# A change to a kernel

A Trainium2 kernel in raw Bass. Each change is traced through the code before it is run; then its result is given, and at the end why.

## The inputs

From the reference program:

~~~python
kernel_name = 'mk_adaln_d1_jaxref_r8_2db6c0'
_drawn_inputs = setup_inputs
def setup_inputs(seed: int=0):
    np.random.seed(seed)
    _w = jnp.asarray
    def _L0_attn_setup():
        import jax, jax.numpy as jnp
        import numpy as np
        BH = 32
        BW = 32
        key = jax.random.key(seed)
        k1, k2, k3, k4 = jax.random.split(key, 4)
        B, S, K, N = (2, 256, 512, 512)
        data = jax.random.normal(k1, (B, S, K), dtype=jnp.float32)
        weight = jax.random.normal(k2, (N, K), dtype=jnp.float32) * 0.02
        bias = jax.random.normal(k3, (N,), dtype=jnp.float32) * 0.02
        Nb, Kb = (N // BH, K // BW)
        block_on = jax.random.uniform(k4, (Nb, Kb)) < 0.3
        mask = jnp.repeat(jnp.repeat(block_on, BH, axis=0), BW, axis=1).astype(jnp.int32)
        return {'data': data, 'mask': mask, 'weight': weight, 'bias': bias}
    _L0_attn_in = _L0_attn_setup()
    def _L0_ffn_setup():
        import jax, jax.numpy as jnp
        import numpy as np
        DIM = 512
        HID = 1376
        R = 16
        SCALING = 32.0 / 16.0
        def _lora_linear(x, w, a, b):
            base = jnp.einsum('bsd,od->bso', x, w)
            low = jnp.einsum('bsr,or->bso', jnp.einsum('bsd,rd->bsr', x, a), b)
            return base + low * SCALING
        key = jax.random.key(seed)
        ks = jax.random.split(key, 10)
        s_in = 1.0 / np.sqrt(DIM)
        s_hid = 1.0 / np.sqrt(HID)
        return {'x': jax.random.normal(ks[0], (4, 256, DIM), jnp.float32), 'w1': jax.random.normal(ks[1], (HID, DIM), jnp.float32) * s_in, 'w3': jax.random.normal(ks[2], (HID, DIM), jnp.float32) * s_in, 'w2': jax.random.normal(ks[3], (DIM, HID), jnp.float32) * s_hid, 'lora_A1': jax.random.normal(ks[4], (R, DIM), jnp.float32) * s_in, 'lora_B1': jax.random.normal(ks[5], (HID, R), jnp.float32) * 0.02, 'lora_A3': jax.random.normal(ks[6], (R, DIM), jnp.float32) * s_in, 'lora_B3': jax.random.normal(ks[7], (HID, R), jnp.float32) * 0.02, 'lora_A2': jax.random.normal(ks[8], (R, HID), jnp.float32) * s_hid, 'lora_B2': jax.random.normal(ks[9], (DIM, R), jnp.float32) * 0.02}
    _L0_ffn_in = _L0_ffn_setup()
    _L0_c = _w((lambda *s: np.random.randn(*s).astype(np.float32) * 0.05)(2, 512))
    _L0_wmod = _w((lambda *s: np.random.randn(*s).astype(np.float32) * 0.05)(512, 6 * 512) * 512 ** (-0.5))
    _d = {'L0_attn_data': _L0_attn_in['data'], 'L0_attn_mask': _L0_attn_in['mask'], 'L0_attn_weight': _L0_attn_in['weight'], 'L0_attn_bias': _L0_attn_in['bias'], 'L0_ffn_w1': _L0_ffn_in['w1'], 'L0_ffn_w3': _L0_ffn_in['w3'], 'L0_ffn_w2': _L0_ffn_in['w2'], 'L0_ffn_lora_A1': _L0_ffn_in['lora_A1'], 'L0_ffn_lora_B1': _L0_ffn_in['lora_B1'], 'L0_ffn_lora_A3': _L0_ffn_in['lora_A3'], 'L0_ffn_lora_B3': _L0_ffn_in['lora_B3'], 'L0_ffn_lora_A2': _L0_ffn_in['lora_A2'], 'L0_ffn_lora_B2': _L0_ffn_in['lora_B2'], 'L0_c': _L0_c, 'L0_wmod': _L0_wmod}
    _x0 = _d['L0_attn_data']
    _d['L0_attn_data'] = jax.random.normal(jax.random.fold_in(jax.random.key(seed), 1), (2, 512, 512), dtype=_x0.dtype)
    del _x0
    return _d
def setup_inputs(seed=0):
    import zlib
    import numpy as np
    out = dict(_drawn_inputs(seed))
    spreads = {}
    factors = {'L0_attn_bias': 8.0}
    for name, (base, spread) in spreads.items():
        noise = np.random.default_rng([zlib.crc32(name.encode()), seed]).standard_normal(out[name].shape)
        drawn = base * np.exp(spread * noise) if base else spread * noise
        out[name] = jnp.asarray(drawn.astype(out[name].dtype))
    for name, factor in factors.items():
        out[name] = (out[name] * factor).astype(out[name].dtype)
    return out
~~~

## The kernel

This version passes the check below. Parts that the changes do not touch are left out, as marked.

~~~python
from contextlib import ExitStack
import numpy as np
import concourse.bass as bass
from concourse import mybir
P = 128
ALU = mybir.AluOpType
ACT = mybir.ActivationFunctionType
AX = mybir.AxisListType
F32 = mybir.dt.float32
F32R = mybir.dt.float32r
I32 = mybir.dt.int32
B, S, D, HID, R = 2, 512, 512, 1376, 16
BLOCK = 32
SCALING = 32.0 / 16.0
EPS = 1e-05
GATE_MIN = 0.25
KT = D // P
T = S // P
TILES = B * T
NORMS = 2 * TILES
HT = -(-HID // P)
# ... lines 22 to 31 stand in the diff
LORA_CUTS = [(LORA_B13, LORA_A13), (LORA_A13, LORA_A2), (LORA_A2, LORA_B2), (LORA_B2, LORA_COLS)]
BLOCK_ONES, KEEP_B, KEEP_A, KEEP_BIAS = 0, P, P + 1, P + 2
# ... lines 34 to 53 stand in the diff
    wmod_rows = wmod.rearrange("(k p) n -> p k n", p=P)
    with ExitStack() as ctx:
        def sb(name, shape, dt=F32, at=ctx):
            return at.enter_context(nc.sbuf_tensor(name, shape, dt))
        def sem(name):
            return ctx.enter_context(nc.semaphore(name))
        xt = sb("xt", [P, B, T, D])
        ht_hi = [sb(f"ht_hi{b}", [P, KT, S], F32R) for b in range(B)]
        ht_lo = [sb(f"ht_lo{b}", [P, KT, S], F32R) for b in range(B)]
        work = sb("work", [P, WORK, D])
        raw = sb("raw", [P, SLOTS, D])
        g = sb("g", [P, S])
        g_hi = [sb(f"g_hi{n}", [P, S], F32R) for n in range(2)]
# ... lines 67 to 78 stand in the diff
        rstd = sb("rstd", [P, NORMS])
        minus_half = sb("minus_half", [P, 1])
        def weight_tiles(js, at):
            for j in js:
                for n in range(2):
                    up_hi[n].append(sb(f"w{n}_hi{j}", [P, KT, WIDTH[j]], F32R, at))
                    up_lo[n].append(sb(f"w{n}_lo{j}", [P, KT, WIDTH[j]], F32R, at))
                down_hi.append(sb(f"w2_hi{j}", [P, D], F32R, at))
                down_lo.append(sb(f"w2_lo{j}", [P, D], F32R, at))
# ... lines 88 to 125 stand in the diff
        parts_ready = sem("parts_ready")
        mask_summed = sem("mask_summed")
        mask_out = sem("mask_out")
        block_on_ready = sem("block_on_ready")
        wa_masked = sem("wa_masked")
# ... lines 131 to 143 stand in the diff
        exponent_ready = sem("exponent_ready")
        variance_ready = sem("variance_ready")
        rstd_ready = sem("rstd_ready")
        normed = sem("normed")
        turned = sem("turned")
        h_ready = sem("h_ready")
        h_high_ready = sem("h_high_ready")
        h_low_ready = sem("h_low_ready")
        attn_out = sem("attn_out")
        attn_gated = sem("attn_gated")
        x1_ready = sem("x1_ready")
# ... lines 155 to 164 left out
        down_out = sem("down_out")
        down_gated = sem("down_gated")
# ... lines 167 to 175 stand in the diff
        def weight_parts(r):
            j, n = divmod(r, 3)
            if n < 2:
                src = raw[:, r % SLOTS, 0:KT * WIDTH[j]].rearrange("p (k n) -> p k n", k=KT)
                return src, up_hi[n][j][:], up_lo[n][j][:]
            return raw[0:WIDTH[j], r % SLOTS], down_hi[j][0:WIDTH[j]], down_lo[j][0:WIDTH[j]]
        def tile_of(i):
            return (i % TILES) // T, i % T
        block = ctx.enter_context(nc.Block())
# ... lines 185 to 197 stand in the diff
                    sp.wait_ge(w_ready, r - SLOTS + 1)
                sp.dma_start(raw[:, r % SLOTS], ffn[r]).then_inc(raw_loaded[r % SLOTS], 16)
            for n in range(TILES):
                sp.wait_ge(x2_ready, n + 1)
                sp.dma_start(out_rows[n // T, :, n % T], xt[:, n // T, n % T]).then_inc(stored, 16)
# ... lines 203 to 208 stand in the diff
                pool.wait_ge(moments_ready, i + 1)
                nc.gpsimd.tensor_scalar(var_eps[:, i:i + 1], moments[:, i, 1:2], EPS, None,
                                        ALU.add).then_inc(variance_ready, 1)
                pool.wait_ge(variance_ready, i + 1)
                nc.gpsimd.tensor_tensor(rstd[:, i:i + 1], var_eps[:, i:i + 1], minus_half[:],
                                        ALU.pow).then_inc(rstd_ready, 1)
            def low(i):
                b, t = tile_of(i)
                pool.wait_ge(h_high_ready, i + 1)
# ... lines 218 to 281 stand in the diff
                if i >= TILES:
                    act.wait_ge(attn_out, T * (b + 1))
                nc.scalar.activation(ht_hi[b][:, :, t * P:(t + 1) * P],
                                     work[:, i % WORK].rearrange("p (k s) -> p k s", k=KT),
                                     ACT.Copy).then_inc(h_high_ready, 1)
            def weight_high(r):
# ... lines 288 to 307 stand in the diff
                more = s + 2 < HT
                if more:
                    weight_high(3 * (s + 2))
# ... lines 311 to 313 left out
                nc.scalar.activation(g[0:w], up_a[0:w], ACT.Silu).then_inc(silu_ready, 1)
                if more:
                    weight_high(3 * (s + 2) + 1)
                act.wait_ge(g_ready, s + 1)
# ... lines 318 to 325 stand in the diff
                b, t = tile_of(i)
                if i < TILES:
                    dve.wait_ge(x_loaded[b], 16)
                else:
                    dve.wait_ge(x1_ready, i - TILES + 1)
                if i >= 2:
                    dve.wait_ge(moments_ready, i - 1)
                nc.vector.bn_stats(stats[:, i % 2], xt[:, b, t]).then_inc(stats_ready, 1)
                dve.wait_ge(stats_ready, i + 1)
                nc.vector.bn_aggr(moments[:, i], stats[:, i % 2]).then_inc(moments_ready, 1)
            def norm(i):
                b, t = tile_of(i)
                dve.wait_ge(rstd_ready, i + 1)
                if i >= WORK:
# ... lines 340 to 390 stand in the diff
                cols = D if r % 3 == 2 else KT * WIDTH[r // 3]
                dve.wait_ge(raw_loaded[r % SLOTS], 16 * (r // SLOTS + 1))
                dve.wait_ge(merge_out, r + 1)
                w = raw[0:rows, r % SLOTS, 0:cols]
                nc.vector.scalar_tensor_tensor(w, side[SIDE[("merge", r)] % 2][0:rows, 0:cols], SCALING, w,
                                               ALU.mult, ALU.add).then_inc(merged, 1)
            def weight_low(r):
                src, high, low = weight_parts(r)
                dve.wait_ge(w_high_ready, r + 1)
                nc.vector.tensor_tensor(low, src, f32(high), ALU.subtract).then_inc(w_ready, 1)
# ... lines 401 to 414 stand in the diff
            moment(2)
# ... lines 416 to 425 stand in the diff
            dve.wait_ge(mask_out, 1)
# ... lines 427 to 497 stand in the diff
                    weight_low(3 * (s + 2) - 1)
                if more:
                    merge(3 * (s + 2) + 1)
                    weight_low(3 * (s + 2))
                dve.wait_ge(silu_ready, s + 1)
                dve.wait_ge(h3_out, s + 1)
                nc.vector.tensor_tensor(g[0:w], up_b[0:w], g[0:w], ALU.mult).then_inc(g_ready, 1)
                if more:
                    merge(3 * (s + 2) + 2)
                    weight_low(3 * (s + 2) + 1)
# ... lines 508 to 520 stand in the diff
            for n in range(T, TILES):
                down_end(n)
        @block.tensor
        def _(pe):
            def free_side(job):
# ... lines 526 to 532 stand in the diff
                pe.wait_ge(normed, i + 1)
                for k in range(KT):
                    last = nc.tensor.transpose(dst[:, k * P:(k + 1) * P], work[:, i % WORK, k * P:(k + 1) * P],
# ... lines 536 to 569 stand in the diff
                w = WIDTH[j]
                dst = free_side(("merge", r))
                if n < 2:
                    rows = slice(n * RANKS, (n + 1) * RANKS)
                    for k in range(KT):
                        last = nc.tensor.matmul(dst[:, k * w:(k + 1) * w],
                                                parts[rows, LORA_A13 + k * P:LORA_A13 + (k + 1) * P],
                                                parts[rows, LORA_B13 + j * P:LORA_B13 + j * P + w],
                                                start=True, stop=True)
                else:
                    rows = slice((j % 2) * RANKS, (j % 2 + 1) * RANKS)
                    at = LORA_A2 + (j // 2) * P
                    last = nc.tensor.matmul(dst[0:w], parts[rows, at:at + w], parts[rows, LORA_B2:LORA_B2 + D],
                                            start=True, stop=True)
                last.then_inc(merge_out, 1)
            def up(s, n, dst, signal):
                b, j = divmod(s, HT)
                w = WIDTH[j]
                pe.wait_ge(w_ready, 3 * j + n + 1)
                for k in range(KT):
                    nc.tensor.matmul(dst[0:w], up_hi[n][j][:, k], ht_hi[b][:, k], start=(k == 0), stop=False)
                    nc.tensor.matmul(dst[0:w], up_hi[n][j][:, k], ht_lo[b][:, k], start=False, stop=False)
                    last = nc.tensor.matmul(dst[0:w], up_lo[n][j][:, k], ht_hi[b][:, k], start=False,
                                            stop=(k == KT - 1))
                last.then_inc(signal, 1)
            def down(s, t):
                b, j = divmod(s, HT)
                w = WIDTH[j]
# ... lines 598 to 607 stand in the diff
                last = nc.tensor.matmul(acc[t][:], lo, down_hi[j][0:w], start=False, stop=(j == HT - 1))
# ... lines 609 to 654 stand in the diff
                    pe.wait_ge(h_low_ready, NORMS)
                if more:
                    merge(3 * (s + 2))
                if s:
                    pe.wait_ge(silu_ready, s)
                up(s, 0, up_a, h1_out)
                if more:
                    merge(3 * (s + 2) + 1)
                if s:
                    pe.wait_ge(g_ready, s)
                up(s, 1, up_b, h3_out)
                if more:
                    merge(3 * (s + 2) + 2)
# ... lines 668 to 677 stand in the diff
    def by_feature(m):
        return m.reshape(KT, P, -1).transpose(1, 0, 2)
    ffn = np.zeros((3 * HT, P, D), np.float32)
    for j, w in enumerate(WIDTH):
        for n, up in enumerate((w1, w3)):
# ... lines 683 to 687 left out
    for n, (a, b) in enumerate(((a1, b1), (a3, b3))):
        rows = slice(n * RANKS, (n + 1) * RANKS)
# ... lines 690 to 692 left out
    for j, w in enumerate(WIDTH):
        at = LORA_A2 + (j // 2) * P
# ... lines 695 to 701 left out
    return {
# ... lines 703 to 705 left out
        "bias": np.tile(bias, (2, 1)),
# ... lines 707 to 730 left out
~~~

## The check

Each version is built for the chip and then run in the instruction-level simulator with its race detector on. The run must end, and the outputs must be finite and agree with the reference within bounds. A version can fail by a data race, a semaphore race, a deadlock, NaN or inf, wrong values, a read of memory that it has not written, or a refusal by the build. The simulator fills memory that was never written with NaN and refuses most reads of bytes that still belong to an earlier tile. The race detector takes semaphore waits and drains, with what follows from them, as order. Queue order serves between TensorE's matmuls and transposes, except in the row-tile case below; on another engine it does not order a compute instruction's write after an earlier compute instruction's read, whatever the distance. It also counts as data races, when nothing orders them, two engines on one PSUM bank and 32-partition quadrant, reads included; two matmuls from different row tiles of one tiling mode into one bank and quadrant; and two Pool instructions in which different Q7 cores both read or both write the same 16 partitions, the cores being counted from each operand's start partition. A wait on an engine's compute instruction covers its earlier compute instructions. Most reads of SBUF or PSUM bytes last written under another tensor's name are refused, padding included.

## Change 1, to the kernel above

~~~diff
--- before.py
+++ after.py
@@ -22,10 +22,15 @@
 WIDTH = [min(P, HID - j * P) for j in range(HT)]
 NB = D // BLOCK
 SLOTS = 5
-WORK = 3
+WORK = 4
 EARLY_TILES = 2
 RANKS = 4 * R
-SHIFT_A, SCALE_A, GATE_A, SHIFT_F, SCALE_F, GATE_F = (n * KT for n in range(6))
+SHIFT_A, SCALE_A, GATE_A, SHIFT_F, SCALE_F, GATE_F = range(6)
+QUAD = 32
+BOTH = 0
+MOD_PASSES = [[(SHIFT_A, BOTH), (SCALE_A, BOTH)],
+              [(GATE_A, 1), (GATE_A, 2), (GATE_F, 1), (GATE_F, 2)],
+              [(SHIFT_F, BOTH), (SCALE_F, BOTH)]]
 A2_COLS = -(-HT // 2) * P
 LORA_B13, LORA_A13, LORA_A2, LORA_B2 = 0, HID, HID + D, HID + D + A2_COLS
 LORA_COLS = LORA_B2 + D
@@ -34,20 +39,21 @@
 CONST_COLS = P + 3
 MERGES = [("merge", r) for r in range(3 * HT)]
 def side_jobs():
-    jobs = [("mask", 0), ("mod", 0), ("mod", 1), ("gate", 0), ("gate", 1)]
-    jobs += [("norm", i) for i in (4, 5, 6, 7)] + [("mod", 2)]
-    jobs += [("norm", 8), ("norm", 9), MERGES[0], ("norm", 10), MERGES[1], MERGES[2], ("norm", 11)]
-    jobs += MERGES[3:6]
-    for j in range(HT):
-        jobs += MERGES[3 * (j + 2):3 * (j + 3)]
-        if j < T:
-            jobs.append(("norm", NORMS - T + j))
-        elif j < T + B:
-            jobs.append(("gate", B + j - T))
+    def norm(i):
+        return ("norm", i)
+    def attn(a):
+        return ("attn", a)
+    jobs = [("mod", 0), ("cols", 0), ("mask", 0), ("mod", 1), norm(4), norm(5), ("mod", 2), norm(6), ("cols", 1),
+            norm(7), attn(4), norm(8), attn(5), norm(9), MERGES[0], norm(10), MERGES[1], norm(11), *MERGES[2:6]]
+    for s in range(HT):
+        jobs += MERGES[3 * (s + 2):3 * (s + 3)]
+        if s < 2:
+            jobs.append(attn(T + 2 + s))
+        elif s < 2 + T:
+            jobs.append(norm(NORMS - T + s - 2))
     return jobs
 SIDE_JOBS = side_jobs()
 SIDE = {job: n for n, job in enumerate(SIDE_JOBS)}
-MOD_PARTS = [(SHIFT_A, 2 * KT), (GATE_A, KT), (SHIFT_F, 3 * KT)]
 def build(nc, x, mask, weight, bias, ffn, lora, c, wmod, identity, consts, out):
     x_rows = x.rearrange("(b p t) d -> b p t d", b=B, p=P)
     out_rows = out.rearrange("b (p t) d -> b p t d", p=P)
@@ -67,12 +73,8 @@
         g_lo = [sb(f"g_lo{n}", [P, S], F32R) for n in range(2)]
         gate_row = sb("gate_row", [P, B, D])
         parts = sb("parts", [P, LORA_COLS], F32R)
-        ident = sb("ident", [P, P])
-        mod = sb("mod", [P, 6 * KT, B])
-        one_plus = sb("one_plus", [P, 2 * KT, B])
-        gates = sb("gates", [P, 2 * KT, B])
-        gate_sign = sb("gate_sign", [P, KT, B])
-        gate_size = sb("gate_size", [P, KT, B])
+        shift = sb("shift", [P, 2, KT, B])
+        one_plus = sb("one_plus", [P, 2, KT, B])
         stats = sb("stats", [P, 2, 6])
         moments = sb("moments", [P, NORMS, 2])
         var_eps = sb("var_eps", [P, NORMS])
@@ -88,38 +90,38 @@
         up_hi, up_lo, down_hi, down_lo = [[], []], [[], []], [], []
         weight_tiles(range(EARLY_TILES), ctx)
         with ExitStack() as early:
-            const = sb("const", [P, CONST_COLS], at=early)
-            wmod_sb = sb("wmod_sb", [P, KT, 6 * D], at=early)
             mask_sb = sb("mask_sb", [P, KT, D], I32, at=early)
             wa = sb("wa", [P, KT, D], at=early)
-            wa_hi = sb("wa_hi", [P, KT, D], F32R, at=early)
-            wa_lo = sb("wa_lo", [P, KT, D], F32R, at=early)
+            wmod_sb = sb("wmod_sb", [P, KT, 6 * D], at=early)
             lora_raw = sb("lora_raw", [P, LORA_COLS], at=early)
+            const = sb("const", [P, CONST_COLS], at=early)
             mask_part = sb("mask_part", [P, KT * NB], at=early)
             block_on = sb("block_on", [P, KT * NB], at=early)
             ct = sb("ct", [P, KT, B], at=early)
-            silu_c = sb("silu_c", [P, KT, B], at=early)
+            silu_c = sb("silu_c", [P, KT, 1 + B, QUAD], at=early)
+            mod_rows = sb("mod_rows", [2 * QUAD, D], at=early)
+            gated = sb("gated", [P, D], at=early)
             bias_raw = sb("bias_raw", [2, D], at=early)
+            wa_hi = [sb(f"wa_hi{k}", [P, D], F32R, at=early) for k in range(KT)]
+            wa_lo = [sb(f"wa_lo{k}", [P, D], F32R, at=early) for k in range(KT)]
+            gates = sb("gates", [P, D], at=early)
+            ident = sb("ident", [P, P], at=early)
             bias_parts = sb("bias_parts", [2, D], F32R, at=early)
             ones = sb("ones", [2, P], F32R, at=early)
-            ones_f = sb("ones_f", [2, P], at=early)
         weight_tiles(range(EARLY_TILES, HT), ctx)
         acc = [ctx.enter_context(nc.psum_tensor(f"acc{t}", [P, D], F32)) for t in range(T)]
         up_a = ctx.enter_context(nc.psum_tensor("up_a", [P, S], F32))
         up_b = ctx.enter_context(nc.psum_tensor("up_b", [P, S], F32))
         side = [ctx.enter_context(nc.psum_tensor(f"side{n}", [P, 512], F32)) for n in range(2)]
-        attn_bank = [*acc, up_a, up_b, acc[0], acc[1]]
         c_loaded = sem("c_loaded")
         const_loaded = sem("const_loaded")
         ident_loaded = sem("ident_loaded")
         bias_loaded = sem("bias_loaded")
         mask_loaded = sem("mask_loaded")
-        wa_loaded = sem("wa_loaded")
         lora_loaded = sem("lora_loaded")
         silu_c_ready = sem("silu_c_ready")
         bias_high_ready = sem("bias_high_ready")
         bias_ready = sem("bias_ready")
-        ones_set = sem("ones_set")
         ones_ready = sem("ones_ready")
         parts_high_ready = sem("parts_high_ready")
         parts_kept = sem("parts_kept")
@@ -131,13 +133,13 @@
         wa_high_ready = sem("wa_high_ready")
         wa_ready = sem("wa_ready")
         mod_out = sem("mod_out")
-        mod_copied = sem("mod_copied")
-        mod_ready = sem("mod_ready")
+        gates_ready = sem("gates_ready")
+        cols_ready = sem("cols_ready")
+        cols_out = sem("cols_out")
+        gate_rows_read = sem("gate_rows_read")
+        mod_rows_ready = sem("mod_rows_ready")
+        silu_c_cleared = sem("silu_c_cleared")
         gate_sign_ready = sem("gate_sign_ready")
-        gate_size_ready = sem("gate_size_ready")
-        gate_ready = sem("gate_ready")
-        gate_spread = sem("gate_spread")
-        gate_out = sem("gate_out")
         gate_row_ready = sem("gate_row_ready")
         stats_ready = sem("stats_ready")
         moments_ready = sem("moments_ready")
@@ -167,9 +169,11 @@
         x2_ready = sem("x2_ready")
         stored = sem("stored")
         x_loaded = [sem(f"x_loaded{b}") for b in range(B)]
-        wmod_loaded = [sem(f"wmod_loaded{n}") for n in range(len(MOD_PARTS))]
+        wmod_a_loaded = [sem(f"wmod_a_loaded{k}") for k in range(KT)]
+        wmod_loaded = {n: sem(f"wmod_loaded{n}") for n in (GATE_A, GATE_F, SHIFT_F, SCALE_F)}
+        wa_loaded = [sem(f"wa_loaded{k}") for k in range(KT)]
         raw_loaded = [sem(f"raw_loaded{n}") for n in range(SLOTS)]
-        side_read = {"mask": block_on_ready, "mod": mod_copied, "gate": gate_row_ready, "norm": h_ready,
+        side_read = {"mask": block_on_ready, "cols": cols_ready, "norm": h_ready, "attn": attn_gated,
                      "merge": merged}
         def f32(ap):
             return ap.bitcast(F32)
@@ -185,13 +189,19 @@
         @block.sync
         def _(sp):
             sp.dma_start(xt[:, 0], x_rows[0]).then_inc(x_loaded[0], 16)
+            for k in range(KT):
+                sp.dma_start(wmod_sb[:, k, 0:2 * D], wmod_rows[:, k, 0:2 * D]).then_inc(wmod_a_loaded[k], 16)
             sp.dma_start(mask_sb[:], mask).then_inc(mask_loaded, 16)
-            sp.dma_start(wa[:], weight).then_inc(wa_loaded, 16)
-            for n, (first, count) in enumerate(MOD_PARTS):
-                cols = slice(first * P, (first + count) * P)
+            for k in range(KT):
+                sp.dma_start(wa[:, k], weight[:, k]).then_inc(wa_loaded[k], 16)
+            def load_vector(n):
+                cols = slice(n * D, (n + 1) * D)
                 sp.dma_start(wmod_sb[:, :, cols], wmod_rows[:, :, cols]).then_inc(wmod_loaded[n], 16)
-                if n == 1:
-                    sp.dma_start(xt[:, 1], x_rows[1]).then_inc(x_loaded[1], 16)
+            load_vector(GATE_A)
+            load_vector(GATE_F)
+            sp.dma_start(xt[:, 1], x_rows[1]).then_inc(x_loaded[1], 16)
+            load_vector(SHIFT_F)
+            load_vector(SCALE_F)
             sp.dma_start(lora_raw[:], lora).then_inc(lora_loaded, 16)
             for r in range(3 * HT):
                 if r >= SLOTS:
@@ -203,6 +213,7 @@
             sp.wait_ge(stored, 16 * TILES)
         @block.gpsimd
         def _(pool):
+            nc.gpsimd.memset(silu_c[:], 0.0).then_inc(silu_c_cleared, 1)
             nc.gpsimd.memset(minus_half[:], -0.5).then_inc(exponent_ready, 1)
             pool.wait_ge(exponent_ready, 1)
             def root(i):
@@ -218,64 +229,69 @@
                 nc.gpsimd.tensor_tensor(
                     ht_lo[b][:, :, t * P:(t + 1) * P], work[:, i % WORK].rearrange("p (k s) -> p k s", k=KT),
                     f32(ht_hi[b][:, :, t * P:(t + 1) * P]), ALU.subtract).then_inc(h_low_ready, 1)
-            def spread(n):
-                kind, b = divmod(n, B)
-                pool.wait_ge(gate_ready, kind + 1)
-                if kind:
-                    pool.wait_ge(attn_gated, T * (b + 1))
-                nc.gpsimd.tensor_copy(gate_row[:, b].rearrange("p (k m) -> p k m", k=KT),
-                                      gates[:, kind * KT:(kind + 1) * KT, b:b + 1].broadcast_to([P, KT, P])
-                                      ).then_inc(gate_spread, 1)
-            for i in range(WORK):
+            def gate_rows(n):
+                pool.wait_ge(gates_ready, 1)
+                pool.wait_ge(h_low_ready, T if n < B else TILES + T)
+                if n >= B:
+                    pool.wait_ge(attn_gated, T * (n - B + 1))
+                nc.gpsimd.partition_broadcast(gate_row[:, n % B], gates[n * QUAD:n * QUAD + 1]
+                                              ).then_inc(gate_row_ready, 1)
+                pool.wait_ge(gate_row_ready, n + 1)
+            for i in range(T):
                 root(i)
-            low(0)
-            root(3)
-            low(1)
-            low(2)
-            low(3)
+            for i in range(T):
+                low(i)
+            gate_rows(0)
+            gate_rows(1)
             root(4)
             root(5)
-            spread(0)
-            spread(1)
+            root(6)
             low(4)
-            root(6)
+            root(7)
+            root(8)
             low(5)
-            root(7)
+            root(9)
             low(6)
-            low(7)
-            root(8)
-            root(9)
-            low(8)
             root(10)
-            low(9)
-            for n, (lo, hi) in enumerate(LORA_CUTS):
-                keep = KEEP_A if n in (1, 2) else KEEP_B
-                pool.wait_ge(parts_high_ready, n + 1)
-                nc.gpsimd.tensor_scalar(parts[:, lo:hi], f32(parts[:, lo:hi]), const[:, keep:keep + 1], None,
-                                        ALU.mult).then_inc(parts_kept, 1)
-                pool.wait_ge(parts_kept, n + 1)
-                nc.gpsimd.tensor_tensor(parts[:, lo:hi], f32(parts[:, lo:hi]), lora_raw[:, lo:hi],
-                                        ALU.add).then_inc(parts_ready, 1)
             root(11)
-            low(10)
-            low(11)
+            for i in range(7, 12):
+                low(i)
             for i in range(TILES + T, NORMS):
                 root(i)
+            pool.wait_ge(rstd_ready, NORMS)
+            gate_rows(2)
+            gate_rows(3)
+            for i in range(TILES + T, NORMS):
                 low(i)
-            spread(2)
-            spread(3)
         @block.scalar
         def _(act):
             act.dma_start(ct[:], c).then_inc(c_loaded, 16)
+            act.dma_start(ident[:], identity).then_inc(ident_loaded, 16)
             act.dma_start(const[:], consts).then_inc(const_loaded, 16)
-            act.dma_start(ident[:], identity).then_inc(ident_loaded, 16)
             act.dma_start(bias_raw[:], bias).then_inc(bias_loaded, 16)
             act.wait_ge(c_loaded, 16)
-            nc.scalar.activation(silu_c[:], ct[:], ACT.Silu).then_inc(silu_c_ready, 1)
+            act.wait_ge(silu_c_cleared, 1)
+            nc.scalar.activation(silu_c[:, :, BOTH, 0:B], ct[:], ACT.Silu).then_inc(silu_c_ready, 1)
+            nc.scalar.activation(silu_c[:, :, 1:1 + B, 0], ct[:], ACT.Silu).then_inc(silu_c_ready, 1)
             act.wait_ge(bias_loaded, 16)
             nc.scalar.activation(bias_parts[:], bias_raw[:], ACT.Copy).then_inc(bias_high_ready, 1)
-            act.wait_ge(wa_masked, 1)
-            nc.scalar.activation(wa_hi[:], wa[:], ACT.Copy).then_inc(wa_high_ready, 1)
+            def modulation(n):
+                act.wait_ge(mod_out, 2 * n + 1)
+                if n:
+                    act.wait_ge(cols_out, n)
+                nc.scalar.activation(mod_rows[:], side[SIDE[("mod", 2 * n)] % 2][0:2 * QUAD], ACT.Copy
+                                     ).then_inc(mod_rows_ready, 1)
+            def modulate(i):
+                b, t = tile_of(i)
+                second = i // TILES
+                act.wait_ge(turned, i + 1)
+                act.wait_ge(cols_ready, second + 1)
+                src = side[SIDE[("norm", i)] % 2] if i >= T else acc[i]
+                for k in range(KT):
+                    last = nc.scalar.activation(
+                        work[:, i % WORK, k * P:(k + 1) * P], src[:, k * P:(k + 1) * P], ACT.Identity,
+                        bias=shift[:, second, k, b:b + 1], scale=one_plus[:, second, k, b:b + 1])
+                last.then_inc(h_ready, 1)
             def high(i):
                 b, t = tile_of(i)
                 act.wait_ge(h_ready, i + 1)
@@ -288,20 +304,42 @@
                 act.wait_ge(merged, r + 1)
                 src, dst, _ = weight_parts(r)
                 nc.scalar.activation(dst, src, ACT.Copy).then_inc(w_high_ready, 1)
-            for i in range(T):
+            modulation(0)
+            for i in range(2):
+                modulate(i)
                 high(i)
-            for i in range(T, TILES + 2):
+            for k in range(KT):
+                act.wait_ge(wa_masked, k + 1)
+                nc.scalar.activation(wa_hi[k][:], wa[:, k], ACT.Copy).then_inc(wa_high_ready, 1)
+            for i in range(2, T):
+                modulate(i)
                 high(i)
-                if i == TILES - 1:
-                    act.wait_ge(lora_loaded, 16)
-                    for lo, hi in LORA_CUTS:
-                        nc.scalar.activation(parts[:, lo:hi], lora_raw[:, lo:hi], ACT.Copy).then_inc(parts_high_ready, 1)
+            act.wait_ge(mod_out, 2)
+            src = side[SIDE[("mod", 1)] % 2]
+            nc.scalar.activation(gated[:], src[:], ACT.Copy).then_inc(gate_rows_read, 1)
+            nc.scalar.activation(g[:], src[:], ACT.Abs, scale=2.0).then_inc(gate_rows_read, 1)
+            modulate(4)
+            high(4)
+            modulate(5)
+            high(5)
+            modulation(1)
+            modulate(6)
+            high(6)
+            modulate(7)
+            high(7)
+            act.wait_ge(lora_loaded, 16)
+            for lo, hi in LORA_CUTS:
+                nc.scalar.activation(parts[:, lo:hi], lora_raw[:, lo:hi], ACT.Copy).then_inc(parts_high_ready, 1)
+            for i in (8, 9):
+                modulate(i)
+                high(i)
             weight_high(0)
+            modulate(10)
             high(10)
             weight_high(1)
-            weight_high(2)
+            modulate(11)
             high(11)
-            for r in range(3, 6):
+            for r in range(2, 6):
                 weight_high(r)
             for s in range(B * HT):
                 w = WIDTH[s % HT]
@@ -318,8 +356,9 @@
                 nc.scalar.activation(g_hi[s % 2][0:w], g[0:w], ACT.Copy).then_inc(g_high_ready, 1)
                 if more:
                     weight_high(3 * (s + 2) + 2)
-                if s < T:
-                    high(TILES + T + s)
+                if 2 <= s < 2 + T:
+                    modulate(TILES + T + s - 2)
+                    high(TILES + T + s - 2)
         @block.vector
         def _(dve):
             def moment(i):
@@ -340,51 +379,22 @@
                     dve.wait_ge(h_low_ready, i - WORK + 1)
                 nc.vector.tensor_scalar(work[:, i % WORK], xt[:, b, t], moments[:, i, 0:1], rstd[:, i:i + 1],
                                         ALU.subtract, ALU.mult).then_inc(normed, 1)
-            def modulate(i):
-                b, t = tile_of(i)
-                second = i // TILES
-                dve.wait_ge(turned, i + 1)
-                src = side[SIDE[("norm", i)] % 2] if i >= T else acc[i]
-                for k in range(KT):
-                    last = nc.vector.tensor_scalar(
-                        work[:, i % WORK, k * P:(k + 1) * P], src[:, k * P:(k + 1) * P],
-                        one_plus[:, KT * second + k, b:b + 1],
-                        mod[:, (SHIFT_F if second else SHIFT_A) + k, b:b + 1], ALU.mult, ALU.add)
-                last.then_inc(h_ready, 1)
-            def modulation(n):
-                first, count = MOD_PARTS[n]
-                dve.wait_ge(mod_out, n + 1)
-                nc.vector.tensor_copy(mod[:, first:first + count].rearrange("p n b -> p (n b)"),
-                                      side[SIDE[("mod", n)] % 2][:, 0:count * B]).then_inc(mod_copied, 1)
-                dve.wait_ge(mod_copied, n + 1)
-            def scale_plus_one(first, n):
-                nc.vector.tensor_scalar(one_plus[:, n * KT:(n + 1) * KT], mod[:, first:first + KT], 1.0, None,
-                                        ALU.add).then_inc(mod_ready, 1)
-                dve.wait_ge(mod_ready, n + 1)
-            def gate(first, n):
-                src = mod[:, first:first + KT]
-                nc.vector.tensor_scalar(gate_sign[:], src, 0.0, 2.0, ALU.is_ge, ALU.mult).then_inc(gate_sign_ready, 1)
-                nc.vector.scalar_tensor_tensor(gate_size[:], src, -1.0, src, ALU.mult, ALU.max
-                                               ).then_inc(gate_size_ready, 1)
-                dve.wait_ge(gate_size_ready, 2 * n + 1)
-                nc.vector.tensor_scalar(gate_size[:], gate_size[:], GATE_MIN, None, ALU.max
-                                        ).then_inc(gate_size_ready, 1)
-                dve.wait_ge(gate_sign_ready, n + 1)
-                dve.wait_ge(gate_size_ready, 2 * n + 2)
-                nc.vector.scalar_tensor_tensor(gates[:, n * KT:(n + 1) * KT], gate_sign[:], -1.0, gate_size[:],
-                                               ALU.add, ALU.mult).then_inc(gate_ready, 1)
-            def gate_rows(n):
-                dve.wait_ge(gate_out, n + 1)
-                nc.vector.tensor_copy(gate_row[:, n % B], side[SIDE[("gate", n)] % 2][:]).then_inc(gate_row_ready, 1)
-                dve.wait_ge(gate_row_ready, n + 1)
+            def columns(n):
+                dve.wait_ge(cols_out, n + 1)
+                src = side[SIDE[("cols", n)] % 2][:, 0:KT * 2 * QUAD].rearrange("p (k g b) -> p k g b", k=KT, g=2)
+                nc.vector.tensor_copy(shift[:, n], src[:, :, 0, 0:B])
+                nc.vector.tensor_scalar(one_plus[:, n], src[:, :, 1, 0:B], 1.0, None, ALU.add
+                                        ).then_inc(cols_ready, 1)
             def attn_end(a):
                 b, t = divmod(a, T)
                 dve.wait_ge(attn_out, a + 1)
                 if a:
                     dve.wait_ge(x1_ready, a)
-                nc.vector.tensor_tensor(g[:], attn_bank[a][:], gate_row[:, b], ALU.mult).then_inc(attn_gated, 1)
+                dve.wait_ge(gate_row_ready, b + 1)
+                src = side[SIDE[("attn", a)] % 2] if a >= T else acc[a]
+                nc.vector.tensor_tensor(gated[:], src[:], gate_row[:, b], ALU.mult).then_inc(attn_gated, 1)
                 dve.wait_ge(attn_gated, a + 1)
-                nc.vector.tensor_tensor(xt[:, b, t], g[:], xt[:, b, t], ALU.add).then_inc(x1_ready, 1)
+                nc.vector.tensor_tensor(xt[:, b, t], gated[:], xt[:, b, t], ALU.add).then_inc(x1_ready, 1)
             def merge(r):
                 src, _, _ = weight_parts(r)
                 rows = WIDTH[r // 3] if r % 3 == 2 else P
@@ -401,14 +411,12 @@
             def down_end(n):
                 b, t = divmod(n, T)
                 dve.wait_ge(down_out, n + 1)
+                dve.wait_ge(gate_row_ready, B + b + 1)
                 if n >= WORK:
                     dve.wait_ge(x2_ready, n - WORK + 1)
                 nc.vector.tensor_tensor(work[:, n % WORK], acc[t][:], gate_row[:, b], ALU.mult).then_inc(down_gated, 1)
                 dve.wait_ge(down_gated, n + 1)
                 nc.vector.tensor_tensor(xt[:, b, t], work[:, n % WORK], xt[:, b, t], ALU.add).then_inc(x2_ready, 1)
-            nc.vector.memset(ones_f[:], 1.0).then_inc(ones_set, 1)
-            dve.wait_ge(ones_set, 1)
-            nc.vector.tensor_copy(ones[:], ones_f[:]).then_inc(ones_ready, 1)
             moment(0)
             moment(1)
             norm(0)
@@ -416,10 +424,13 @@
             norm(1)
             moment(3)
             norm(2)
+            norm(3)
             dve.wait_ge(const_loaded, 16)
+            nc.vector.tensor_scalar(ones[:], const[0:2, 0:P], 0.0, 1.0, ALU.mult, ALU.add).then_inc(ones_ready, 1)
             dve.wait_ge(bias_high_ready, 1)
             nc.vector.scalar_tensor_tensor(bias_parts[:], f32(bias_parts[:]), const[0:2, KEEP_BIAS:KEEP_BIAS + 1],
                                            bias_raw[:], ALU.mult, ALU.add).then_inc(bias_ready, 1)
+            columns(0)
             dve.wait_ge(mask_loaded, 16)
             nc.vector.tensor_reduce(mask_part[:], mask_sb[:].rearrange("p k (n c) -> p (k n) c", c=BLOCK),
                                     AX.X, ALU.add).then_inc(mask_summed, 1)
@@ -427,71 +438,66 @@
             nc.vector.tensor_scalar(block_on[:], side[SIDE[("mask", 0)] % 2][:, 0:KT * NB], 0.0, None,
                                     ALU.is_gt).then_inc(block_on_ready, 1)
             dve.wait_ge(block_on_ready, 1)
-            dve.wait_ge(wa_loaded, 16)
-            wa_blocks = wa[:].rearrange("p k (n c) -> p (k n) c", c=BLOCK)
-            nc.vector.tensor_tensor(wa_blocks, wa_blocks, block_on[:].unsqueeze(2).broadcast_to([P, KT * NB, BLOCK]),
-                                    ALU.mult).then_inc(wa_masked, 1)
-            dve.wait_ge(wa_high_ready, 1)
-            nc.vector.tensor_tensor(wa_lo[:], wa[:], f32(wa_hi[:]), ALU.subtract).then_inc(wa_ready, 1)
-            modulation(0)
-            scale_plus_one(SCALE_A, 0)
-            modulate(0)
-            norm(3)
-            modulate(1)
-            modulate(2)
-            modulate(3)
+            def mask_weight(k):
+                dve.wait_ge(wa_loaded[k], 16)
+                blocks = wa[:, k].rearrange("p (n c) -> p n c", c=BLOCK)
+                nc.vector.tensor_tensor(blocks, blocks,
+                                        block_on[:, k * NB:(k + 1) * NB].unsqueeze(2).broadcast_to([P, NB, BLOCK]),
+                                        ALU.mult).then_inc(wa_masked, 1)
+            mask_weight(0)
+            for k in range(KT):
+                if k + 1 < KT:
+                    mask_weight(k + 1)
+                dve.wait_ge(wa_high_ready, k + 1)
+                nc.vector.tensor_tensor(wa_lo[k][:], wa[:, k], f32(wa_hi[k][:]), ALU.subtract).then_inc(wa_ready, 1)
+            dve.wait_ge(gate_rows_read, 2)
+            nc.vector.tensor_scalar(gated[:], gated[:], 0.0, -0.5, ALU.is_ge, ALU.add
+                                    ).then_inc(gate_sign_ready, 1)
+            dve.wait_ge(gate_sign_ready, 1)
+            nc.vector.scalar_tensor_tensor(gates[:], g[:], 2 * GATE_MIN, gated[:], ALU.max, ALU.mult
+                                           ).then_inc(gates_ready, 1)
+            dve.wait_ge(gates_ready, 1)
             moment(4)
+            norm(4)
             moment(5)
-            modulation(1)
-            gate(GATE_A, 0)
-            norm(4)
-            gate_rows(0)
-            gate_rows(1)
+            norm(5)
             attn_end(0)
-            modulate(4)
-            norm(5)
             moment(6)
+            norm(6)
             attn_end(1)
-            modulate(5)
-            norm(6)
             moment(7)
+            norm(7)
+            moment(8)
             attn_end(2)
-            modulate(6)
-            norm(7)
+            moment(9)
             attn_end(3)
-            modulate(7)
-            moment(8)
-            modulation(2)
-            scale_plus_one(SCALE_F, 1)
-            gate(GATE_F, 1)
+            moment(10)
+            moment(11)
+            columns(1)
             norm(8)
-            moment(9)
-            modulate(8)
             norm(9)
-            moment(10)
+            for n, (lo, hi) in enumerate(LORA_CUTS):
+                keep = KEEP_A if n in (1, 2) else KEEP_B
+                dve.wait_ge(parts_high_ready, n + 1)
+                nc.vector.scalar_tensor_tensor(parts[:, lo:hi], f32(parts[:, lo:hi]), const[:, keep:keep + 1],
+                                               lora_raw[:, lo:hi], ALU.mult, ALU.add).then_inc(parts_ready, 1)
             attn_end(4)
-            modulate(9)
             norm(10)
-            moment(11)
+            attn_end(5)
+            norm(11)
             merge(0)
-            modulate(10)
-            norm(11)
-            merge(1)
-            weight_low(0)
-            attn_end(5)
-            merge(2)
-            weight_low(1)
-            modulate(11)
-            for r in range(3, 6):
+            for r in range(1, 6):
                 merge(r)
                 weight_low(r - 1)
-            attn_end(6)
-            attn_end(7)
             moment(12)
             norm(12)
+            moment(13)
+            norm(13)
             for s in range(B * HT):
                 w = WIDTH[s % HT]
                 more = s + 2 < HT
+                if s == T + 2:
+                    dve.wait_ge(gate_row_ready, 2 * B)
                 if s + 2 <= HT:
                     if more:
                         merge(3 * (s + 2))
@@ -508,13 +514,10 @@
                 dve.wait_ge(g_high_ready, s + 1)
                 nc.vector.tensor_tensor(g_lo[s % 2][0:w], g[0:w], f32(g_hi[s % 2][0:w]),
                                         ALU.subtract).then_inc(g_low_ready, 1)
-                if s < T:
-                    modulate(TILES + T + s)
-                    if s + 1 < T:
-                        moment(TILES + T + s + 1)
-                        norm(TILES + T + s + 1)
-                elif s < T + B:
-                    gate_rows(B + s - T)
+                if s < 2:
+                    attn_end(T + 2 + s)
+                    moment(TILES + T + 2 + s)
+                    norm(TILES + T + 2 + s)
                 if s == HT:
                     for n in range(T):
                         down_end(n)
@@ -526,7 +529,10 @@
                 n = SIDE[job]
                 if n >= 2:
                     kind, index = SIDE_JOBS[n - 2]
-                    pe.wait_ge(side_read[kind], index + 1)
+                    if kind == "mod":
+                        pe.wait_ge(*((gate_rows_read, 2) if index == 1 else (mod_rows_ready, index // 2 + 1)))
+                    else:
+                        pe.wait_ge(side_read[kind], index + 1)
                 return side[n % 2]
             def turn(i):
                 dst = free_side(("norm", i)) if i >= T else acc[i]
@@ -536,34 +542,36 @@
                                                ident[:])
                 last.then_inc(turned, 1)
             def modulation(n):
-                first, count = MOD_PARTS[n]
                 dst = free_side(("mod", n))
-                pe.wait_ge(wmod_loaded[n], 16)
-                for m in range(count):
-                    for k in range(KT):
-                        last = nc.tensor.matmul(dst[:, m * B:(m + 1) * B],
-                                                wmod_sb[:, k, (first + m) * P:(first + m + 1) * P], silu_c[:, k],
+                for k in range(KT):
+                    if n == 0:
+                        pe.wait_ge(wmod_a_loaded[k], 16)
+                    for q, (vector, variant) in enumerate(MOD_PASSES[n]):
+                        if n and k == 0:
+                            pe.wait_ge(wmod_loaded[vector], 16)
+                        last = nc.tensor.matmul(dst[q * QUAD:(q + 1) * QUAD], silu_c[:, k, variant],
+                                                wmod_sb[:, k, vector * D:(vector + 1) * D],
                                                 start=(k == 0), stop=(k == KT - 1))
                 last.then_inc(mod_out, 1)
-            def gate_rows(n):
-                dst = free_side(("gate", n))
-                pe.wait_ge(gate_spread, n + 1)
+            def columns(n):
+                dst = free_side(("cols", n))
+                pe.wait_ge(mod_rows_ready, n + 1)
                 for k in range(KT):
-                    last = nc.tensor.transpose(dst[:, k * P:(k + 1) * P], gate_row[:, n % B, k * P:(k + 1) * P],
-                                               ident[:])
-                last.then_inc(gate_out, 1)
+                    last = nc.tensor.transpose(dst[:, k * 2 * QUAD:(k + 1) * 2 * QUAD],
+                                               mod_rows[:, k * P:(k + 1) * P], ident[0:2 * QUAD, 0:2 * QUAD])
+                last.then_inc(cols_out, 1)
             def attention(a):
                 b, t = divmod(a, T)
-                dst = attn_bank[a]
+                dst = free_side(("attn", a)) if a >= T else acc[a]
                 pe.wait_ge(h_low_ready, a + 1)
-                if a >= T + 2:
-                    pe.wait_ge(attn_gated, a - T - 1)
                 nc.tensor.matmul(dst[:], ones[:], bias_parts[:], start=True, stop=False)
                 for k in range(KT):
+                    if a == 0:
+                        pe.wait_ge(wa_ready, k + 1)
                     hi, lo = (h[b][:, k, t * P:(t + 1) * P] for h in (ht_hi, ht_lo))
-                    nc.tensor.matmul(dst[:], hi, wa_hi[:, k], start=False, stop=False)
-                    nc.tensor.matmul(dst[:], hi, wa_lo[:, k], start=False, stop=False)
-                    last = nc.tensor.matmul(dst[:], lo, wa_hi[:, k], start=False, stop=(k == KT - 1))
+                    nc.tensor.matmul(dst[:], hi, wa_hi[k][:], start=False, stop=False)
+                    nc.tensor.matmul(dst[:], hi, wa_lo[k][:], start=False, stop=False)
+                    last = nc.tensor.matmul(dst[:], lo, wa_hi[k][:], start=False, stop=(k == KT - 1))
                 last.then_inc(attn_out, 1)
             def merge(r):
                 j, n = divmod(r, 3)
@@ -598,10 +606,7 @@
                 pe.wait_ge(g_low_ready, s + 1)
                 pe.wait_ge(w_ready, 3 * j + 3)
                 if j == 0:
-                    if b:
-                        pe.wait_ge(down_gated, t + 1)
-                    else:
-                        pe.wait_ge(attn_gated, TILES)
+                    pe.wait_ge(*((down_gated, t + 1) if b else (attn_gated, t + 1)))
                 hi, lo = (h[s % 2][0:w, t * P:(t + 1) * P] for h in (g_hi, g_lo))
                 nc.tensor.matmul(acc[t][:], hi, down_hi[j][0:w], start=(j == 0), stop=False)
                 nc.tensor.matmul(acc[t][:], hi, down_lo[j][0:w], start=False, stop=False)
@@ -609,46 +614,40 @@
                 if j == HT - 1:
                     last.then_inc(down_out, 1)
             pe.wait_ge(ident_loaded, 16)
-            for i in range(WORK):
+            for i in range(T):
                 turn(i)
+            pe.wait_ge(silu_c_ready, 2)
+            modulation(0)
+            columns(0)
             pe.wait_ge(const_loaded, 16)
             pe.wait_ge(mask_summed, 1)
             nc.tensor.matmul(free_side(("mask", 0))[:, 0:KT * NB], const[:, BLOCK_ONES:BLOCK_ONES + P], mask_part[:],
                              start=True, stop=True).then_inc(mask_out, 1)
-            pe.wait_ge(silu_c_ready, 1)
-            modulation(0)
-            pe.wait_ge(wa_ready, 1)
             pe.wait_ge(ones_ready, 1)
             pe.wait_ge(bias_ready, 1)
-            turn(3)
             attention(0)
+            attention(1)
             modulation(1)
-            attention(1)
-            gate_rows(0)
-            gate_rows(1)
             attention(2)
             turn(4)
+            attention(3)
             turn(5)
-            attention(3)
+            modulation(2)
             turn(6)
+            columns(1)
+            turn(7)
             attention(4)
-            turn(7)
-            modulation(2)
+            turn(8)
             attention(5)
-            turn(8)
-            attention(6)
             turn(9)
-            attention(7)
             pe.wait_ge(parts_ready, len(LORA_CUTS))
             merge(0)
             turn(10)
             merge(1)
-            merge(2)
             turn(11)
-            for r in range(3, 6):
+            for r in range(2, 6):
                 merge(r)
             pe.wait_ge(h_low_ready, TILES + T)
-            pe.wait_ge(attn_gated, T + 2)
             for s in range(B * HT):
                 more = s + 2 < HT
                 if s == HT:
@@ -668,10 +667,10 @@
                 if s:
                     for t in range(T):
                         down(s - 1, t)
-                if s < T:
-                    turn(TILES + T + s)
-                elif s < T + B:
-                    gate_rows(B + s - T)
+                if s < 2:
+                    attention(T + 2 + s)
+                elif s < 2 + T:
+                    turn(TILES + T + s - 2)
             for t in range(T):
                 down(B * HT - 1, t)
 def launch_inputs(x, mask, weight, bias, w1, w3, w2, a1, b1, a3, b3, a2, b2, c, wmod):
~~~

### Trace

1. Hunks in order:
- Constants: `WORK` 3→4, vector indices, `MOD_PASSES`, `side_jobs`.
- Tensors: `ident` and `gates` move into `early`; `shift`, `one_plus`, `silu_c`, `mod_rows`, `gated` and per-k `wa_hi/lo` are new or reshaped.
- PSUM and semaphores: `attn_bank` goes; per-chunk load semaphores and `cols_*`, `gate_rows_read`, `mod_rows_ready` come.
- SP: split loads. Pool: memset of `silu_c`, `gate_rows` by `partition_broadcast`, LoRA work removed.
- ACT: `modulation`, `modulate`, gate reads. DVE: `columns`, gates, LoRA parts, new order.
- PE: `modulation`, `columns`, `attention` into `side` for a>=4, new order.

2. Does SBUF still fit? Permanent bytes per partition: xt 16384, ht 32768, work 8192, raw 10240, g 2048, g_hi/g_lo 8192, gate_row 4096, parts 12672. These make 94592. Small tensors padded to 32 add 480. Tiles 0 and 1 add 24576, giving 119648. Late tiles: 8×12288+10240=108544. Early: 8192+8192+49152+12672+544+256+256+32+1536+2048+2048+2048+8192+8192+2048+512+2048+512=108480, under the late total. The sum is 228192, against 224 KiB = 229376. The Trainium skill also names a 16 KiB scratch, which leaves 212992. The passing version sums to 226912, which exceeds that figure, so a full 16 KiB scratch cannot be taken from this build's space. The new sum fits by 1184 bytes if the whole active size is open.

3. Does late weight data overwrite early tensors still in use? Offsets within the region: gated 82880–84928, gates 103360–105408, ident 105408–105920. Tile j starts at (j-2)·12288.
- `ident` lies in `w2_hi10` (104448–106496), written by `weight_high(32)` at s=8. Its last use is `turn(15)` at s=5, and ACT waited `turned` 16 there. Closed.
- `gates` lies under `w1_lo10` and `w2_hi10`. The Pool's last read is `gate_rows(3)`. DVE at s=6 runs `dve.wait_ge(gate_row_ready, 2 * B)`, and ACT's write follows `merged` 33 from s=8. Closed.
- `gated` lies under tile 8, s=6. Its last read is the x1 add of tile 7. `moment(15)` waits `x1_ready` 8, so DVE's own write-after-read is ordered by a semaphore.
- `wa_hi`, `wa_lo`, `ones` and `bias_parts` are last read by `attention(7)` at s=1. Tiles 9 and 10 come at s=7 and s=8, after `attn_out` 8.
- `wa` lies partly under tile 2. DVE's reads are covered since PE waits `wa_ready` 4 before finishing `attention(0)`, whose `attn_out` DVE awaits.

4. Do side slots match PE order? Jobs: 0 mod0, 1 cols0, 2 mask, 3 mod1, 4 norm4, 5 norm5, 6 mod2, 7 norm6, 8 cols1, 9 norm7, 10 attn4, 11 norm8, 12 attn5, 13 norm9, 14 M0, 15 norm10, 16 M1, 17 norm11, 18–21 M2–M5. PE issues the same order. In the loop: s=0 gives M6–M8 at 22–24 and attn6 at 25; s=2 gives 30–32 and norm12 at 33. Those match too.
Reader waits: mask takes `mod_rows_ready` 1, mod1 takes `cols_ready` 1, norm5 takes `(gate_rows_read, 2)`, cols1 takes `mod_rows_ready` 2, attn4 takes `cols_ready` 2, merge(0) takes `attn_gated` 6. Each is signalled by the last reader of that bank, so no two engines meet there.

5. Are the modulation values right? `silu_c` is zeroed; ACT waits `silu_c_cleared`, then fills variant 0 columns 0..1 and column 0 of variants 1 and 2. PE waits `silu_c_ready` 2. mod0 writes quadrant 0 (shift) and quadrant 1 (scale). The k-loop interleaves two groups with `start=(k == 0)`, but the Trainium skill's PSUM page makes the cleared zone per bank and quadrant, so they are independent. All 32 rows of each quadrant are written, so `mod_rows` reads no stale rows. `columns` transposes [64,128] to [128,64], with 4×64 columns per bank. The view `(k g b)` with g=2, b=32 picks batch b at feature k·128+p. That is the layout `modulate` indexes.

6. Gates: mod1 writes rows 0, 32, 64, 96 as A/batch0, A/batch1, F/batch0, F/batch1. `gated` becomes ±0.5, `g` is 2|x|, and max with 0.5 times ±0.5 gives ±max(|x|,0.25), the old formula with ≥0 positive. `gates[n * QUAD:n * QUAD + 1]` matches n. DVE waits `gate_rows_read` 2, `gate_sign_ready` and `gates_ready` before reusing `gated`.

7. Do Pool cores collide around `partition_broadcast`? The Trainium skill's GPSIMD page says that consecutive Pool instructions are no barrier between cores. Before n=0, `h_low_ready` T covers everything earlier. Before n=2, `rstd_ready` NORMS covers the roots. Each call ends in `pool.wait_ge(gate_row_ready, n + 1)`. The overwrite of row b waits `attn_gated` 4 or 8. Source and destination are SBUF, so the engine may reach both. Its exact build rules are not stated by the Trainium skill.

8. Work slots: `norm(i)` waits `h_low_ready` i-3. For i=4 that is 1, for i=15 it is 12. ACT's in-place `modulate` waits `turned`, so PE has read the slot, and `high` waits `h_ready`. `down_end(0)` reuses slot 0 only after silu of s=11, behind PE's wait on `h_low_ready` 16.

9. acc banks: `attention(a)` for a<4 waits `h_low_ready` a+1, which follows ACT's read of acc[a]. `down(0,t)` waits `attn_gated` t+1, and only attentions 0–3 use acc, so the looser wait suffices. `ht_hi` overwrite by `high(8)` waits `attn_out` 4; by `high(12)`, 8. Pool's `low` follows through `h_high_ready`.

10. Could the new orders deadlock?
- Start: norm3 needs root(3), which needs no slot release. PE turns 0–3, mod0, ACT mod_rows, cols0, DVE `columns(0)`, mask sum, PE mask. ACT makes `wa_hi` after high(1), and DVE makes `wa_lo`; attention(0), (1), mod1; ACT gate reads; DVE gates; Pool broadcasts; root(4), norm4.
- Middle: `attn_end(0)` comes before `moment(6)`, and both its inputs exist. mod2 waits `h_ready` 5, given after turn4. `columns(1)` needs cols_out 2, which PE reaches after turn(6). turn(7) needs norm7, which DVE issues earlier. norm(9) needs root(9), behind only low(5). attention(5) needs `attn_gated` 5, after DVE's parts; ACT supplies `parts_high_ready` after high(7). merge(0) needs `attn_gated` 6, and DVE reaches `attn_end(5)` after norm(10), which needs low(6) and root(10).
- Tail of the prologue: norm(11) needs low(7). merge(5) needs raw slot 0 again, freed by `weight_low(0)`.
- Loop: s=0 attention(6) needs `merged` 8; s=1 merge(10) needs `attn_gated` 7. moment/norm 14 and 15 use root(14) and root(15), before `gate_rows(2)`. `gate_rows(3)` needs `attn_gated` 8 from s=1, and DVE blocks for it only at s=6. No cycle appears.

11. LoRA parts and `ones`: DVE fuses keep·high+raw, with `parts_high_ready` per cut and `const_loaded` seen earlier. `ones` is const·0+1, finite if const is. `bias_ready` and `ones_ready` are awaited by PE.

12. Nothing found fails. The riskiest access is Pool's late read of `gates` under the tile 10 weights, closed by `dve.wait_ge(gate_row_ready, 2 * B)`. What remains open is the narrow SBUF margin and the build's acceptance of `partition_broadcast`. The forecast is that the version passes.

Verdict before the run: it passes the check (chance of passing: 80 in 100).

### Result

The version passed the check.

## Why change 1 passed

A near version failed with a data race:

~~~text
RaceCondition: Serialization hazard (Pool instruction with Q7 core 2 reading SBUF partitions 32-47 then Pool instruction with Q7 core 0 reading SBUF partitions 32-47): the earlier instruction is Pool instruction #19 and engine Pool is only synchronized with Pool instructions through #17 when the current instruction issues; two Q7 cores both reading, or both writing, the same 16 SBUF partitions at the same time can corrupt data and hang the Pool engine (seen on trn2 hardware). Make the Pool engine wait for the earlier instruction's completion before it issues the current one.
Earlier instruction:
[cut]
~~~

From that version to this one (the hunks that bear on the fault; 7 others are left out):

~~~diff
--- before.py
+++ after.py
@@ -232,8 +232,10 @@
             def gate_rows(n):
                 pool.wait_ge(gates_ready, 1)
+                pool.wait_ge(h_low_ready, T if n < B else TILES + T)
                 if n >= B:
                     pool.wait_ge(attn_gated, T * (n - B + 1))
                 nc.gpsimd.partition_broadcast(gate_row[:, n % B], gates[n * QUAD:n * QUAD + 1]
                                               ).then_inc(gate_row_ready, 1)
+                pool.wait_ge(gate_row_ready, n + 1)
             for i in range(T):
                 root(i)
@@ -257,4 +259,5 @@
             for i in range(TILES + T, NORMS):
                 root(i)
+            pool.wait_ge(rstd_ready, NORMS)
             gate_rows(2)
             gate_rows(3)
~~~

The version passed. The easiest place to break was around `partition_broadcast` on Pool. Its source `gates[n * QUAD:n * QUAD + 1]` starts at partition 32 for n=1. By the settled rule, cores are counted from the operand's start partition, so core 0 reads partitions 32-47, which a full-height Pool instruction reads with core 2. The message gives the rule: two Q7 cores both reading the same 16 partitions need a completion wait between them.

In the near version `gate_rows` waited only `gates_ready` before n=1. `gates_ready` follows the modulation pass behind `attention(1)`, which awaited `h_low_ready` 2. So `low(0)` and `low(1)` were covered, `low(2)` and `low(3)` were not. The message's later instruction is `gate_rows(1)`, since only n=1 starts at 32. The earlier one, #19, is likely `low(3)`, and #17 likely `low(1)`.

Here `pool.wait_ge(h_low_ready, T if n < B else TILES + T)` covers all four lows. `pool.wait_ge(gate_row_ready, n + 1)` holds back `root(4)` after the broadcast. `pool.wait_ge(rstd_ready, NORMS)` does the same work for the late roots before `gate_rows(2)` and `gate_rows(3)`.

On a chip. No chip run of this version is shown, and a pass in the simulator leaves that open.

The trace in hindsight. The forecast was right, and step 7 decided it: it quotes the wait on `h_low_ready` T, the wait on `rstd_ready` NORMS and the closing wait of each call. It did not spell out the start-partition core map that makes them necessary.

One slip, in step 10: "norm(9) needs root(9), behind only low(5)". The Pool order is `low(4)`, `root(7)`, `root(8)`, `low(5)`, `root(9)`, so `low(4)` also stands before it. No cycle follows.

The SBUF sums recount to 228192 and 226912, leaving 1184 bytes of 229376. The pass settles both doubts of step 12, the space and the builder's acceptance of `partition_broadcast`, for the check only. Its acceptance was left open rather than guessed.

To carry over. When a change adds a Pool instruction whose operand starts at a partition other than 0, recount its Q7 cores from that start and look for completion waits against the Pool instructions both before and after it.
